# A change to a kernel

A Trainium2 kernel in raw Bass. Each change is traced through the code before it is run; then its result is given, and at the end why.

## The inputs

From the reference program:

~~~python
kernel_name = 'mk_flamingo_gated_d1_seqx_r8_ae8b08'
~~~

The reference program's inputs, by name, type and shape:

~~~text
x: float32 [128, 64, 128]
ctx_1024: float32 [128, 64, 128]
mask_BxS2_ik0: int32 [128, 64]
g_xattn: float32 [1]
g_ffn: float32 [1]
L0_xattn_WQ: float32 [128, 128]
L0_xattn_WK: float32 [128, 128]
L0_xattn_WV: float32 [128, 128]
L0_xattn_WO: float32 [128, 128]
L0_ffn_gate_w: float32 [8, 128]
L0_ffn_gate_b: float32 [8]
L0_ffn_w1: float32 [8, 128, 128]
L0_ffn_b1: float32 [8, 128]
L0_ffn_w3: float32 [8, 128, 128]
L0_ffn_b3: float32 [8, 128]
L0_ffn_w2: float32 [8, 128, 128]
L0_ffn_b2: float32 [8, 128]
L0_ffn_ws1: float32 [256, 128]
L0_ffn_bs1: float32 [256]
L0_ffn_ws3: float32 [256, 128]
L0_ffn_bs3: float32 [256]
L0_ffn_ws2: float32 [128, 256]
L0_ffn_bs2: float32 [128]
~~~

## The kernel

This version passes the check below. Parts that the changes do not touch are left out, as marked.

~~~python
import concourse.bass as bass
from concourse import mybir
from contextlib import ExitStack
BATCH, SEQ, DIM, HEADS = 128, 64, 128, 16
DK = DIM // HEADS
EXPERTS, INTER, TOPK, SHARED = 8, 128, 2, 256
TOKENS = BATCH * SEQ
TILE = 128
TILES = TOKENS // TILE
UT = 2
UNITS = TILES // UT
UTOK = UT * TILE
GT = 2 * UT
# ... lines 14 to 16 left out
SCORE_SCALE = float(DK) ** -0.5
HG = 4
VW = 2 * DK + 2
ROW = DIM + 2
ETILE = 256
REGION = TOKENS + ETILE
SPARE = EXPERTS * REGION
ETILES = (TOPK * TOKENS // ETILE + EXPERTS - 1 + 1) // 2 * 2
SPARES = ETILES - TOPK * TOKENS // ETILE
PADS = EXPERTS + SPARES
WROW = 3 * INTER + 2 + DIM
SLOTS = 8
CG = 4
class At:
    def __init__(self, it, k):
        self.n = it * 2 + k
        self.half = it + k // 2
        self.par = k % 2
        self.known = isinstance(it, int)
    def exists(self):
        return (not self.known) or 0 <= self.n < UNITS
    def later_than(self, m):
        return (not self.known) or self.n >= m
class Links:
    def __init__(self, engine, sem):
        self.engine, self.sem, self.count, self.base = engine, sem, 0, 0
    def done(self, ins):
        ins.then_inc(self.sem, 1)
        self.count += 1
    def wait(self, apart=False):
# ... lines 47 to 50 left out
def wait_apart(engine, *waits):
    for s, v in waits:
        engine.wait_ge(s, v)
    engine.nop(nofuse=True)
# ... lines 55 to 59 left out
def build_program(nc, x, ctx_in, mask, g_xattn, g_ffn, wq, wk, wv, wo, gate_w, gate_b, experts,
                  ws1, bs1, ws3, bs3, ws2, bs2, consts, dest_rows, pad_rows, out):
    f32, bf16, i32, u32 = mybir.dt.float32, mybir.dt.bfloat16, mybir.dt.int32, mybir.dt.uint32
# ... lines 63 to 68 left out
    results = nc.dram_tensor("expert_results", [TOPK * TOKENS + PADS * ETILE, DIM], f32, kind="Internal").ap()
    ctx = ExitStack()
    with ctx:
# ... lines 72 to 75 left out
        X = sb("X", [128, TILES, DIM])
        X2T = sb("X2T", [128, TOKENS])
        CST = sb("CST", [128, consts.shape[1]])
        DEST = sb("DEST", [128, TOPK, TILES], i32)
# ... lines 80 to 84 left out
        ident, hmask, iota8, base8, tri8, iota_tiles = (
            at[n] for n in ("ident", "hmask", "iota8", "base8", "tri8", "iota_tiles"))
        IB = sb("IB", [128, 128], bf16)
        TRI = sb("TRI", [128, SEQ], bf16)
        RANK = sb("RANK", [128, 128], bf16)
        ONES = sb("ONES", [128, 128], bf16)
        TG = sb("TG", [128, 2])
        NM = sb("NM", [128, TILES])
        CARRY = sb("CARRY", [128, GT + 1, EXPERTS], bf16)
        WQ, WK, WV, WO = (sb(n, [128, DIM]) for n in ("WQ", "WK", "WV", "WO"))
# ... lines 95 to 97 left out
        WS2 = sb("WS2", [128, SHARED // 128, DIM])
        BS = sb("BS", [128, 2, SHARED // 128])
        BS2 = sb("BS2", [128, DIM])
        BANKS = ctx.enter_context(nc.psum_tensor("BANKS", [128, 8, 512], f32))
        PS = [BANKS[:, i, :] for i in range(8)]
        with ExitStack() as own:
            MI = own.enter_context(nc.sbuf_tensor("MI", [TILES, TILE], i32))
            MF = own.enter_context(nc.sbuf_tensor("MF", [TILES, TILE], f32))
# ... lines 106 to 108 left out
            loads = [(CST[:, :], consts), (DEST[:, :, :], dest_rows), (MI[:, :], mask_rows),
                     (G2[:, 0:1], g_xattn.partition_broadcast(128)), (G2[:, 1:2], g_ffn.partition_broadcast(128)),
                     (WQ[:, :], wq), (WK[:, :], wk), (WV[:, :], wv), (WO[:, :], wo), (GW[:, :], gate_w),
# ... lines 112 to 121 left out
            def _(act):
# ... lines 123 to 125 left out
                nc.scalar.activation(TG[:, :], G2[:, :], ACT.Tanh).then_inc(setup, 1)
            @block.vector
            def _(dve):
                dve.wait_ge(loaded, 16 * len(loads))
                nc.vector.tensor_scalar(MF[:, :], MI[:, :], 0.0, None, ALU.is_equal).then_inc(mask_float, 1)
                for dst, name in ((IB, "ident"), (TRI, "tri"), (RANK, "rank"), (ONES, "ones")):
# ... lines 132 to 136 left out
            def _(pe):
                pe.wait_ge(loaded, 16 * len(loads))
                pe.wait_ge(mask_float, 1)
                nc.tensor.transpose(PS[0][:, 0:TILES], MF[:, :], ident[0:TILES, 0:TILES]).then_inc(mask_turned, 1)
# ... lines 141 to 143 left out
        with ExitStack() as own:
            def sa(name, shape, dt=f32):
                return own.enter_context(nc.sbuf_tensor(name, shape, dt))
            C = sa("C", [128, 2, UT, DIM])
            XN = sa("XN", [128, 2, UT, DIM])
            ST1, ST2 = sa("ST1", [128, UT, 6]), sa("ST2", [128, UT, 6])
            MV1, MV2 = sa("MV1", [128, UT, 2]), sa("MV2", [128, UT, 2])
            RS1, RS2, VE1, VE2 = (sa(n, [128, UT]) for n in ("RS1", "RS2", "VE1", "VE2"))
            RM1 = sa("RM1", [128, UT])
            HALFNEG, EPSV = sa("HALFNEG", [128, UT]), sa("EPSV", [128, UT])
            XCT = sa("XCT", [128, 2, UTOK])
            QT = sa("QT", [128, 2 * UT, SEQ])
            KB = sa("KB", [128, 2 * UT, HG, SEQ])
            MP = sa("MP", [128, 2, UT, SEQ], bf16)
            MX = sa("MX", [128, HG, 8])
            P = sa("P", [128, 2, HG, 512])
            PT = sa("PT", [128, 2, 512])
            VX = sa("VX", [128, 2, 2, UT, HEADS // 2, VW])
            R = sa("R", [128, UT * 8, 2])
            A = sa("A", [128, UT, DIM])
            AT = sa("AT", [128, UTOK])
            X2 = sa("X2", [128, GT, DIM])
            X2G = sa("X2G", [128, GT * TILE])
            LG = sa("LG", [128, GT, EXPERTS])
            M8 = sa("M8", [128, GT, 8])
            I8 = sa("I8", [128, GT, 8], u32)
            IF = sa("IF", [128, GT, TOPK])
            OH = sa("OH", [128, GT, TOPK, EXPERTS])
            OHS = sa("OHS", [128, GT, EXPERTS], bf16)
            NL = sa("NL", [128, GT, EXPERTS + TOPK])
            EX = sa("EX", [128, GT, EXPERTS + TOPK])
            Z, RZ = sa("Z", [128, GT]), sa("RZ", [128, GT])
            RB = sa("RB", [128, GT, EXPERTS])
            OP = sa("OP", [128, GT, TOPK, EXPERTS])
            PF = sa("PF", [128, GT, TOPK])
            IDX = sa("IDX", [128, TOPK, GT], i32)
            STAGE = sa("STAGE", [128, TOPK, GT, ROW])
            S, T, M0, M1 = PS[0:4], PS[4:6], PS[6], PS[7]
            x_in = [sem("x_in0"), sem("x_in1")]
            c_in = [sem("c_in0"), sem("c_in1")]
            (consts_a, stat1, xn_done, mp_done, xc_ready, xc_out, qk_ready, qk_out, v_ready, v_out, s_ready,
             sub_done, exp_done, t_ready, pt_out, pv_ready, norm_done, at_ready, at_out,
             wo_ready, resid, stat2, rs2_done, xn2_done, x2t_ready, x2t_out, x2t_saved, logits_ready, logits_used,
             nl_done, e_done, w_done, oh_done, rank_ready, rank_used, idx_done, stage_x, stage_dest, scattered,
             dve_own, pool_own) = (sem(n) for n in (
                 "consts_a", "stat1", "xn_done", "mp_done", "xc_ready", "xc_out", "qk_ready", "qk_out",
                 "v_ready", "v_out", "s_ready", "sub_done", "exp_done", "t_ready", "pt_out", "pv_ready", "norm_done", "at_ready", "at_out", "wo_ready", "resid", "stat2", "rs2_done",
                 "xn2_done", "x2t_ready", "x2t_out", "x2t_saved", "logits_ready", "logits_used", "nl_done", "e_done",
                 "w_done", "oh_done", "rank_ready", "rank_used", "idx_done", "stage_x", "stage_dest", "scattered",
# ... lines 193 to 214 left out
            def tiles_of(u):
                return bass.ds(u.n * UT, UT)
            @block.sync
            def _(sp):
                def load_x(u):
                    sp.dma_start(X[:, tiles_of(u), :], x_tiles[:, tiles_of(u), :]).then_inc(x_in[u.par], 16)
                def load_c(u):
                    sp.dma_start(C[:, u.par, :, :], ctx_tiles[:, tiles_of(u), :]).then_inc(c_in[u.par], 16)
# ... lines 223 to 226 left out
                def step(it, k):
                    e, f, i, u, w, v, y = around(it, k)
                    f2 = At(it, k + 3)
                    if f2.exists() and f2.later_than(2):
                        sp.wait_ge(x_in[f.par], 16 * (f.half + 1))
                        load_x(f2)
                    if f2.exists() and f2.later_than(2):
                        sp.wait_ge(xc_ready, f.n + 1)
                        load_c(f2)
                    if v.exists() and v.par:
                        sp.wait_ge(x2t_out, v.n + 1)
                        sp.dma_start(X2T[:, bass.ds(v.half * (GT * TILE), GT * TILE)], X2G[:, :]).then_inc(x2t_saved, 16)
# ... lines 239 to 241 left out
            def _(pe):
                pe.wait_ge(consts_a, 3)
                def scores(i, pair):
                    for g in pair:
                        nc.tensor.matmul(S[g][:, :], IB[:, :], spread(MP[:, i.par, :, :], 2, HG), start=True, stop=False,
                                         skip_group_check=True)
                    for t in range(UT):
                        for g in pair:
                            for b in range(2):
                                rows = slice(32 * g, 32 * g + 32)
                                last = nc.tensor.matmul(
                                    S[g][SEQ * b:SEQ * b + SEQ, t * HG * SEQ:(t + 1) * HG * SEQ], QT[rows, 2 * t + b, :],
                                    KB[rows, 2 * t + b, :, :], start=False, stop=(t == 1), tile_position=(32 * g, SEQ * b),
                                    skip_group_check=True)
                    last.then_inc(s_ready, 1)
                def turn_p(u, g):
                    if u.later_than(1) or g >= 2:
                        pe.wait_ge(pt_out, u.n * 4 + g - 1)
                    for c in range(4):
                        last = nc.tensor.transpose(T[g % 2][:, 128 * c:128 * c + 128],
                                                   P[:, u.par, g, 128 * c:128 * c + 128], ident)
                    last.then_inc(t_ready, 1)
                def p_v(u, g):
                    pe.wait_ge(pt_out, u.n * 4 + g + 1)
                    for t in range(UT):
                        for jp in range(2):
                            o = (t * 8 + g * 2 + jp) * VW
                            for b in range(2):
                                c = (2 * t + jp) * 128 + SEQ * b
                                last = nc.tensor.matmul(M0[SEQ * b:SEQ * b + SEQ, o:o + VW], PT[:, g % 2, c:c + SEQ],
# ... lines 272 to 292 stand in the diff
                    if v.exists():
                        pe.wait_ge(xn2_done, v.n + 1)
                        if not w.exists():
                            pe.wait_ge(x2t_out, v.n)
                        for t in range(UT):
                            last = nc.tensor.transpose(T[0][:, UTOK + t * TILE:UTOK + (t + 1) * TILE], X2[:, v.par * UT + t, :], ident)
                        last.then_inc(x2t_ready, 1)
                    if i.exists():
# ... lines 301 to 306 stand in the diff
                        nc.tensor.matmul(M0[:, 0:GT * EXPERTS], ONES[:, :], CARRY[:, 0:GT, :], start=False,
                                         stop=True).then_inc(rank_ready, 1)
                    if v.exists() and v.par:
                        pe.wait_ge(x2t_out, v.n + 1)
                        for t in range(GT):
                            last = nc.tensor.matmul(M0[:, t * EXPERTS:(t + 1) * EXPERTS], X2G[:, t * TILE:(t + 1) * TILE],
                                                    GW[:, :], start=True, stop=True)
# ... lines 314 to 369 stand in the diff
                def copy(dst, src):
                    return nc.scalar.activation(dst, src, ACT.Copy)
# ... lines 372 to 377 stand in the diff
                        act.wait_ge(nl_done, y.half + 1)
                        nc.scalar.activation(EX[:, :, :], NL[:, :, :], ACT.Exp).then_inc(e_done, 1)
                    if w.exists():
                        act.wait_ge(at_ready, w.n + 1)
                        if v.exists():
                            act.wait_ge(x2t_ready, v.n + 1)
                        copy(AT[:, :], T[0][:, 0:UTOK]).then_inc(at_out, 1)
                    if v.exists():
                        act.wait_ge(x2t_ready, v.n + 1)
# ... lines 387 to 421 stand in the diff
                        if v.later_than(2):
# ... lines 423 to 429 stand in the diff
                own_v = Links(dve, dve_own)
                for p in range(2):
                    own_v.done(nc.vector.memset(VX[:, p, :, :, :, :].rearrange("p b t h c -> p (b t h c)"), 0.0))
                own_v.wait()
                for j in range(2):
                    for p in range(2):
                        ins = nc.vector.memset(VX[SEQ * j:SEQ * j + SEQ, p, :, :, :, 2 * DK + j:2 * DK + j + 1].rearrange("p b t h c -> p (b t h) c"), 1.0)
                        if p == 1:
                            ins.then_inc(consts_a, 1)
                        else:
                            own_v.done(ins)
                own_v.wait()
                nc.vector.memset(EPSV[:, :], EPS)
                nc.vector.memset(HALFNEG[:, :], -0.5).then_inc(consts_a, 1)
                def statistics(rows, st, mv, done):
                    for t in range(UT):
                        last = nc.vector.bn_stats(st[:, t, :], rows[t])
                    own_v.done(last)
                    own_v.wait(apart=True)
                    for t in range(UT):
                        last = nc.vector.bn_aggr(mv[:, t, :], st[:, t, :])
                    last.then_inc(done, 1)
                def take_logits(w):
                    g1 = w.half + 1
                    dve.wait_ge(logits_ready, g1)
                    nc.vector.tensor_tensor(LG[:, :, :], M0[:, 0:GT * EXPERTS].rearrange("p (t e) -> p t e", t=GT),
                                            spread(GB[:, :], 1, GT), ALU.add).then_inc(logits_used, 1)
                def choose(w):
                    g1 = w.half + 1
                    wait_apart(dve, (logits_used, g1))
                    for t in range(GT):
                        ins = nc.vector.max(M8[:, t, :], LG[:, t, :])
                    own_v.done(ins)
# ... lines 463 to 465 left out
                    nc.vector.tensor_tensor(NL[:, :, EXPERTS:], M8[:, :, 0:TOPK], M8[:, :, 0:1].broadcast_to([128, GT, TOPK]),
                                            ALU.subtract).then_inc(nl_done, 1)
                    for t in range(GT):
                        ins = nc.vector.max_index(I8[:, t, :], M8[:, t, :], LG[:, t, :])
                    own_v.done(ins)
                    own_v.wait()
                    own_v.done(nc.vector.tensor_copy(IF[:, :, :], I8[:, :, 0:TOPK]))
                    own_v.wait()
                    own_v.done(nc.vector.tensor_tensor(OH[:, :, :, :], spread(spread(iota8, 1, TOPK), 1, GT),
                                                       spread(IF[:, :, :], 3, EXPERTS), ALU.is_equal))
                    own_v.wait()
                    own_v.done(nc.vector.tensor_tensor(OHS[:, :, :], OH[:, :, 0, :], OH[:, :, 1, :], ALU.add))
                    own_v.wait()
                    for t in range(GT):
                        ins = nc.vector.tensor_tensor(CARRY[:, t + 1, :], CARRY[:, t, :], OHS[:, t, :], ALU.add)
                        if t < GT - 1:
                            own_v.done(ins)
                            own_v.wait()
                    ins.then_inc(oh_done, 1)
                def take_ranks(w):
                    g1 = w.half + 1
                    dve.wait_ge(rank_ready, g1)
                    nc.vector.tensor_tensor(RB[:, :, :], M0[:, 0:GT * EXPERTS].rearrange("p (t e) -> p t e", t=GT),
                                            spread(base8, 1, GT), ALU.add).then_inc(rank_used, 1)
                def place(w):
                    g1 = w.half + 1
                    dve.wait_ge(e_done, g1)
                    own_v.done(nc.vector.reduce_sum(Z[:, :], EX[:, :, 0:EXPERTS], AX.X))
                    own_v.wait()
                    own_v.done(nc.vector.reciprocal(RZ[:, :], Z[:, :]))
                    own_v.wait()
                    if w.later_than(2):
                        dve.wait_ge(scattered, 16 * TOPK * GT * w.half)
                    nc.vector.scalar_tensor_tensor(
                        out=STAGE[:, :, :, DIM].rearrange("p s t -> p t s"), in0=EX[:, :, EXPERTS:], scalar=TG[:, 1:2],
                        in1=spread(RZ[:, :], 2, TOPK), op0=ALU.mult, op1=ALU.mult).then_inc(w_done, 1)
                    own_v.done(nc.vector.tensor_copy(CARRY[:, 0, :], CARRY[:, GT, :]))
                    dve.wait_ge(rank_used, g1)
                    own_v.done(nc.vector.tensor_tensor(OP[:, :, :, :], OH[:, :, :, :], spread(RB[:, :, :], 2, TOPK), ALU.mult))
                    own_v.wait()
                    own_v.done(nc.vector.reduce_sum(PF[:, :, :], OP[:, :, :, :], AX.X))
                    own_v.wait()
                    nc.vector.tensor_copy(IDX[:, :, :].rearrange("p s t -> p t s"), PF[:, :, :]).then_inc(idx_done, 1)
                def softmax_shift(i, c):
                    banks = BANKS[:, 2 * c:2 * c + 2, :].rearrange("p g (c k) -> p g c k", c=8)
                    own_v.done(nc.vector.tensor_reduce(out=MX[:, 2 * c:2 * c + 2, :], in_=banks, axis=AX.X, op=ALU.max))
                    own_v.wait()
                    nc.vector.tensor_tensor(P[:, i.par, 2 * c:2 * c + 2, :].rearrange("p g (c k) -> p g c k", c=8), banks,
                                            spread(MX[:, 2 * c:2 * c + 2, :], 3, SEQ), ALU.subtract).then_inc(sub_done, 1)
                def step(it, k):
                    e, f, i, u, w, v, y = around(it, k)
# ... lines 517 to 522 stand in the diff
                        take_ranks(y)
                    if w.exists():
# ... lines 525 to 544 stand in the diff
                            dve.wait_ge(at_ready, u.n)
                        heads = M0[:, 0:UT * 8 * VW].rearrange("p (h c) -> p h c", c=VW)
                        own_v.done(nc.vector.reciprocal(R[:, :, :], heads[:, :, 2 * DK:VW]))
                        own_v.wait()
                        nc.vector.tensor_tensor(
                            A[:, :, :].rearrange("p t (h j c) -> p (t h) j c", j=2, c=DK),
                            heads[:, :, 0:2 * DK].rearrange("p h (j c) -> p h j c", j=2), spread(R[:, :, :], 3, DK),
                            ALU.mult).then_inc(norm_done, 1)
                    if w.exists():
                        dve.wait_ge(rs2_done, w.n + 1)
                        if not w.par and w.later_than(2):
                            dve.wait_ge(stage_x, w.half)
                            dve.wait_ge(x2t_ready, w.n)
                        for t in range(UT):
                            ins = nc.vector.tensor_scalar(
                                X2[:, w.par * UT + t, :], X[:, bass.ds(w.n * UT + t, 1), :], MV2[:, t, 0:1], RS2[:, t:t + 1],
                                ALU.subtract, ALU.mult)
                        ins.then_inc(xn2_done, 1)
                run(dve, step, own_v, DVE_LINKS)
            @block.gpsimd
            def _(pool):
                own_p = Links(pool, pool_own)
                pool.wait_ge(consts_a, 3)
                def rstd(rs, ve, mv):
                    own_p.done(nc.gpsimd.tensor_tensor(ve[:, :], mv[:, :, 1], EPSV[:, :], ALU.add))
                    own_p.wait()
                    return nc.gpsimd.tensor_tensor(rs[:, :], ve[:, :], HALFNEG[:, :], ALU.pow)
                def scatter(y, s):
                    for t in range(GT):
                        nc.gpsimd.indirect_dma_start(
                            routed[:, :], bass.IndirectOffsetOnAxis(ap=IDX[:, s, t:t + 1], axis=0),
                            STAGE[:, s, t, :], None).then_inc(scattered, 16)
                def step(it, k):
                    e, f, i, u, w, v, y = around(it, k)
                    placing = y.exists() and y.par
                    if f.exists():
# ... lines 581 to 596 stand in the diff
                        own_p.wait(apart=True)
                        own_p.done(nc.gpsimd.tensor_tensor(RM1[:, :], RS1[:, :], NM[:, tiles_of(e)], ALU.mult))
                        xn = XN[:, e.par, :, :]
# ... lines 600 to 606 stand in the diff
        with ExitStack() as own:
            def sa(name, shape, dt=f32):
                return own.enter_context(nc.sbuf_tensor(name, shape, dt))
            CNT, CI, NTI, NTF = sa("CNT", [1, EXPERTS]), sa("CI", [1, EXPERTS], i32), sa("NTI", [1, EXPERTS], i32), sa("NTF", [1, EXPERTS])
            CUM8, INC, SKIP = sa("CUM8", [1, EXPERTS, EXPERTS]), sa("INC", [1, EXPERTS]), sa("SKIP", [1, EXPERTS])
            PAST = sa("PAST", [1, ETILES, EXPERTS])
            PSKIP = sa("PSKIP", [1, ETILES, EXPERTS])
            EOF = sa("EOF", [1, ETILES])
            ROF, RO2 = sa("ROF", [1, ETILES]), sa("RO2", [1, ETILES])
            META = sa("META", [1, ETILES, 2], i32)
            XB = sa("XB", [128, SLOTS, 2, 2, ROW])
            WB = sa("WB", [128, SLOTS, 2, WROW])
            XTB = sa("XTB", [128, 2, 2 * ETILE])
            SG = sa("SG", [128, 2, ETILE])
            HT = sa("HT", [128, 2, 2, ETILE])
            YB = sa("YB", [128, 2, 2, DIM])
            YW = sa("YW", [128, 2, 2, 2, DIM])
            SGS = sa("SGS", [128, 2, UTOK])
            HS = sa("HS", [128, 2, 2, UTOK])
            ZB = sa("ZB", [128, UT, DIM])
            TX, H, SH, ZP, YP = PS[0], PS[1:3], PS[3:5], PS[5], PS[6:8]
# ... lines 628 to 653 left out
            def _(sp):
                sp.wait_ge(meta_done, 1)
                for e in range(EXPERTS):
                    count = sp.value_load(CI[0:1, e:e + 1], min_val=0, max_val=TOKENS)
                    sp.dma_start(routed[bass.ds(count + e * REGION, ETILE), :], pad_rows[e * ETILE:(e + 1) * ETILE, :]).then_inc(padded, 16)
                sp.dma_start(routed[SPARE:, :], pad_rows[EXPERTS * ETILE:, :]).then_inc(padded, 16)
                sp.wait_ge(padded, 16 * (EXPERTS + 1))
                def step(it, j):
# ... lines 662 to 666 left out
                    _, places = nc.values_load_multi_w_load_instructions(
                        META[0:1, bass.ds((SLOTS * it + j) * 2, 2), :], engines=[mybir.EngineType.SP], min_val=0,
                        max_val=SPARE + (SPARES - 1) * ETILE, skip_runtime_bounds_check_because=WITHIN)
                    for p in range(2):
                        row, expert = places[2 * p], nc.s_assert_within(
                            places[2 * p + 1], 0, EXPERTS - 1, skip_runtime_bounds_check_because=WITHIN)
                        sp.dma_start(XB[:, b, p, :, :], routed[bass.ds(row, ETILE), :].rearrange("(a p) c -> p a c", p=128)).then_inc(tiles_in[b], 16)
                        sp.dma_start(WB[:, b, p, :], experts[bass.ds(expert * 128, 128), :]).then_inc(tiles_in[b], 16)
                run_b(sp, step)
            @block.tensor
            def _(pe):
                nc.tensor.matmul(PS[7][:, 0:EXPERTS], ONES[:, :], CARRY[:, 0, :], start=True, stop=True).then_inc(count_ready, 1)
                def step(it, j):
# ... lines 680 to 689 left out
                    if has_shared(it, j):
                        if later(it, j, 1):
                            pe.wait_ge(hs_done, 2 * n)
                        cols = X2T[:, bass.ds(n * UTOK, UTOK)]
                        for c in range(2):
                            nc.tensor.matmul(SH[0][:, c * UTOK:(c + 1) * UTOK], WS1[:, c * 128:c * 128 + 128], cols, start=True, stop=True)
                        for c in range(2):
                            last = nc.tensor.matmul(SH[1][:, c * UTOK:(c + 1) * UTOK], WS3[:, c * 128:c * 128 + 128], cols,
                                                    start=True, stop=True)
                        last.then_inc(sh_ready, 1)
                    if is_step(it, j + 1):
# ... lines 701 to 704 left out
                        for p in range(2):
                            for a in range(2):
                                last = nc.tensor.transpose(TX[:, p * ETILE + a * 128:p * ETILE + a * 128 + 128],
                                                           XB[:, b, p, a, 0:DIM], ident)
                        last.then_inc(tx_ready, 1)
                    if later(it, j, 1):
                        for p in range(2):
# ... lines 712 to 714 left out
                            for a in range(2):
                                last = nc.tensor.matmul(YP[p][:, a * DIM:(a + 1) * DIM], HT[:, (j - 1) % 2, p, a * 128:a * 128 + 128],
                                                        WB[:, (j - 1) % SLOTS, p, 256:384], start=True, stop=True)
                            last.then_inc(y_ready, 1)
                        if has_shared(it, j - 1):
# ... lines 720 to 722 left out
                            for t in range(UT):
                                for c in range(2):
                                    last = nc.tensor.matmul(ZP[:, t * DIM:(t + 1) * DIM], HS[:, (j - 1) % 2, c, t * TILE:(t + 1) * TILE],
                                                            WS2[:, c, :], start=(c == 0), stop=(c == 1))
                            last.then_inc(z_ready, 1)
                run_b(pe, step)
            @block.scalar
            def _(act):
                def step(it, j):
# ... lines 732 to 736 left out
                    if has_shared(it, j):
                        act.wait_ge(sh_ready, n + 1)
                        for c in range(2):
                            nc.scalar.activation(SGS[:, c, :], SH[0][:, c * UTOK:(c + 1) * UTOK], ACT.Silu,
                                                 bias=BS[:, 0, c:c + 1]).then_inc(sgs_done, 1)
                    if later(it, j, 1):
# ... lines 743 to 745 left out
                        for p in range(2):
                            act.wait_ge(yb_done, 2 * n - 1 + p)
                            for a in range(2):
                                nc.scalar.activation(YW[:, (j - 1) % 2, p, a, :], YB[:, p, a, :], ACT.Copy,
                                                     scale=XB[:, (j - 1) % SLOTS, p, a, DIM:DIM + 1]).then_inc(yw_done, 1)
                run_b(act, step)
            @block.vector
            def _(dve):
                own_v = Links(dve, meta_own)
                def chain(ins):
                    own_v.done(ins)
# ... lines 757 to 759 left out
                chain(nc.vector.tensor_scalar(NTI[:, :], CI[:, :], float(ETILE - 1), None, ALU.add))
                chain(nc.vector.tensor_scalar(NTI[:, :], NTI[:, :], ETILE.bit_length() - 1, None, ALU.arith_shift_right))
                chain(nc.vector.tensor_copy(NTF[:, :], NTI[:, :]))
                chain(nc.vector.tensor_tensor(CUM8[:, :, :], spread(NTF[:, :], 1, EXPERTS),
                                              tri8[0:1, :].rearrange("p (a b) -> p a b", a=EXPERTS), ALU.mult))
                chain(nc.vector.reduce_sum(INC[:, :], CUM8[:, :, :], AX.X))
                chain(nc.vector.tensor_scalar(SKIP[:, :], NTF[:, :], -float(ETILE), float(REGION), ALU.mult, ALU.add))
                chain(nc.vector.tensor_tensor(PAST[:, :, :], spread(iota_tiles[0:1, :], 2, EXPERTS), spread(INC[:, :], 1, ETILES), ALU.is_ge))
                chain(nc.vector.tensor_tensor(PSKIP[:, :, :], PAST[:, :, :], spread(SKIP[:, :], 1, ETILES), ALU.mult))
                chain(nc.vector.reduce_sum(EOF[:, :], PAST[:, :, :], AX.X))
                chain(nc.vector.reduce_sum(ROF[:, :], PSKIP[:, :, :], AX.X))
                chain(nc.vector.scalar_tensor_tensor(out=RO2[:, :], in0=iota_tiles[0:1, :], scalar=float(ETILE), in1=ROF[:, :],
                                                     op0=ALU.mult, op1=ALU.add))
                chain(nc.vector.tensor_copy(META[:, :, 0], RO2[:, :]))
                nc.vector.tensor_scalar(META[:, :, 1], EOF[:, :], float(EXPERTS - 1), None, ALU.min).then_inc(meta_done, 1)
                def step(it, j):
                    n = SLOTS * it + j
                    if is_step(it, j):
                        for p in range(2):
                            dve.wait_ge(sg_done, 2 * n + p + 1)
                            nc.vector.scalar_tensor_tensor(out=HT[:, j % 2, p, :], in0=H[p][:, ETILE:2 * ETILE], scalar=WB[:, j % SLOTS, p, 385:386],
                                                           in1=SG[:, p, :], op0=ALU.add, op1=ALU.mult).then_inc(ht_done, 1)
                    if has_shared(it, j):
                        for c in range(2):
                            dve.wait_ge(sgs_done, 2 * n + c + 1)
                            nc.vector.scalar_tensor_tensor(out=HS[:, j % 2, c, :], in0=SH[1][:, c * UTOK:(c + 1) * UTOK], scalar=BS[:, 1, c:c + 1],
                                                           in1=SGS[:, c, :], op0=ALU.add, op1=ALU.mult).then_inc(hs_done, 1)
# ... lines 787 to 789 left out
                    if later(it, j, 1):
                        for p in range(2):
# ... lines 792 to 794 left out
                            nc.vector.tensor_tensor(YB[:, p, :, :], YP[p][:, 0:2 * DIM].rearrange("p (a d) -> p a d", a=2),
                                                    spread(WB[:, (j - 1) % SLOTS, p, 386:386 + DIM], 1, 2), ALU.add).then_inc(yb_done, 1)
                        if has_shared(it, j - 1):
# ... lines 798 to 800 left out
                            nc.vector.tensor_tensor(ZB[:, :, :], ZP[:, 0:UT * DIM].rearrange("p (t d) -> p t d", t=UT),
                                                    spread(BS2[:, :], 1, UT), ALU.add).then_inc(zb_done, 1)
                            dve.wait_ge(zb_done, n)
                            here = X[:, bass.ds((n - 1) * UT, UT), :]
                            nc.vector.scalar_tensor_tensor(out=here, in0=ZB[:, :, :], scalar=TG[:, 1:2], in1=here, op0=ALU.mult,
                                                           op1=ALU.add).then_inc(x_done, 1)
                run_b(dve, step)
            @block.gpsimd
            def _(pool):
                def step(it, j):
# ... lines 811 to 814 left out
                    for p in range(2):
                        for a in range(2):
                            wait_apart(pool, (yw_done, 4 * n + 2 * p + a + 1))
                            nc.gpsimd.indirect_dma_start(
                                results[:, :], bass.IndirectOffsetOnAxis(ap=XB[:, b, p, a, DIM + 1:DIM + 2].bitcast(i32), axis=0),
# ... lines 820 to 823 left out
        with ExitStack() as own:
            NB = 4
            YC = own.enter_context(nc.sbuf_tensor("YC", [128, NB, TOPK, CG, DIM], f32))
            YSUM = own.enter_context(nc.sbuf_tensor("YSUM", [128, NB, CG, DIM], f32))
# ... lines 828 to 830 left out
            y_tiles = results[0:TOPK * TOKENS, :].rearrange("(s a p) d -> s p a d", s=TOPK, p=128)
# ... lines 832 to 839 left out
            def _(sp):
                def body(it, b, first):
# ... lines 842 to 844 left out
                    for s in range(TOPK):
                        sp.dma_start(YC[:, b, s, :, :], y_tiles[s, :, bass.ds(n * CG, CG), :]).then_inc(y_in[b], 16)
                run_c(sp, body)
            @block.vector
            def _(dve):
                def body(it, b, first):
# ... lines 851 to 854 left out
                    nc.vector.tensor_tensor(YSUM[:, b, :, :], YC[:, b, 0, :, :], YC[:, b, 1, :, :], ALU.add).then_inc(ysum_done, 1)
                    dve.wait_ge(ysum_done, n + 1)
                    here = X[:, bass.ds(n * CG, CG), :]
                    nc.vector.tensor_tensor(here, here, YSUM[:, b, :, :], ALU.add).then_inc(out_ready, 1)
                run_c(dve, body)
            @block.scalar
            def _(act):
                def body(it, b, first):
                    n = it * NB + b
                    act.wait_ge(out_ready, n + 1)
                    act.dma_start(out_tiles[:, bass.ds(n * CG, CG), :], X[:, bass.ds(n * CG, CG), :]).then_inc(stored, 16)
# ... lines 866 to 868 left out
CONST_WIDTHS = (("ident", 128), ("hmask", HG), ("iota8", EXPERTS), ("base8", EXPERTS), ("tri8", EXPERTS * EXPERTS),
                ("iota_tiles", ETILES), ("tri", SEQ), ("rank", 128), ("ones", 128))
def shape_constants(np):
    p = np.arange(128)
    tables = {
        "ident": np.eye(128),
        "hmask": (p[:, None] // DK) % HG == np.arange(HG)[None, :],
# ... lines 876 to 879 left out
        "tri": np.where(np.arange(SEQ)[None, :] > p[:, None] % SEQ, NEG, 0.0),
# ... lines 881 to 884 left out
    dest = np.arange(TOPK)[None, :, None] * TOKENS + np.arange(TILES)[None, None, :] * TILE + p[:, None, None]
    pad = np.zeros((PADS * ETILE, ROW), np.float32)
    pad.view(np.int32)[:, DIM + 1] = TOPK * TOKENS + np.arange(PADS * ETILE)
    return consts, dest.astype(np.int32), pad
def kernel(**inputs):
# ... lines 890 to 895 left out
    experts = np.concatenate([w("w1").transpose(0, 2, 1), w("w3").transpose(0, 2, 1), w("w2").transpose(0, 2, 1),
                              w("b1")[:, :, None], w("b3")[:, :, None],
                              np.broadcast_to(w("b2")[:, None, :], (EXPERTS, 128, DIM))], axis=2).reshape(EXPERTS * 128, WROW)
    arrays = {
        "x": inputs["x"], "ctx_in": inputs["ctx_1024"], "mask": inputs["mask_BxS2_ik0"], "g_xattn": inputs["g_xattn"],
        "g_ffn": inputs["g_ffn"], "wq": inputs["L0_xattn_WQ"], "wk": inputs["L0_xattn_WK"], "wv": inputs["L0_xattn_WV"],
        "wo": inputs["L0_xattn_WO"], "gate_w": w("gate_w").T, "gate_b": w("gate_b"), "experts": experts,
# ... lines 903 to 916 left out
~~~

## The check

Each version is built for the chip and then run in the instruction-level simulator with its race detector on. The run must end, and the outputs must be finite and agree with the reference within bounds. A version can fail by a data race, a semaphore race, a deadlock, NaN or inf, wrong values, a read of memory that it has not written, or a refusal by the build. The simulator fills memory that was never written with NaN and refuses most reads of bytes that still belong to an earlier tile.

## Change 1, to the kernel above

~~~diff
--- before.py
+++ after.py
@@ -272,21 +272,18 @@
                                                         VX[:, u.par, b, t, 2 * g + jp, :], start=True, stop=True,
                                                         tile_position=(0, SEQ * b))
                     return last
-                def m0_free(v, y, w):
-                    if v.exists() and v.par:
-                        pe.wait_ge(logits_used, v.half + 1)
-                    if y.exists() and y.par:
-                        pe.wait_ge(rank_used, y.half + 1)
                 def step(it, k):
                     e, f, i, u, w, v, y = around(it, k)
                     if i.exists():
-                        pe.wait_ge(qk_out, i.n + 1)
+                        pe.wait_ge(qk_out, 2 * (i.n + 1))
                         pe.wait_ge(mp_done, i.n + 1)
                         if i.later_than(1):
                             pe.wait_ge(sub_done, 2 * i.n - 1)
                         scores(i, (0, 1))
                     if w.exists():
                         pe.wait_ge(norm_done, w.n + 1)
+                        if i.exists():
+                            pe.wait_ge(v_out, 4 * (i.n + 1))
                         for t in range(UT):
                             last = nc.tensor.transpose(T[0][:, t * TILE:(t + 1) * TILE], A[:, t, :], ident)
                         last.then_inc(at_ready, 1)
@@ -301,6 +298,14 @@
                         if i.later_than(1):
                             pe.wait_ge(sub_done, 2 * i.n)
                         scores(i, (2, 3))
+                    if f.exists():
+                        pe.wait_ge(xn_done, f.n + 1)
+                        pe.wait_ge(c_in[f.par], 16 * (f.half + 1))
+                        for t in range(UT):
+                            nc.tensor.transpose(M1[:, t * TILE:(t + 1) * TILE], XN[:, f.par, t, :], ident)
+                        for t in range(UT):
+                            last = nc.tensor.transpose(M1[:, UTOK + t * TILE:UTOK + (t + 1) * TILE], C[:, f.par, t, :], ident)
+                        last.then_inc(xc_ready, 1)
                     if y.exists() and y.par:
                         pe.wait_ge(oh_done, y.half + 1)
                         nc.tensor.matmul(M0[:, 0:GT * EXPERTS], RANK[:, :], OHS[:, :, :], start=True, stop=False)
@@ -314,56 +319,40 @@
                         last.then_inc(logits_ready, 1)
                     if w.exists():
                         pe.wait_ge(at_out, w.n + 1)
-                        if i.exists():
-                            pe.wait_ge(v_out, 4 * (i.n + 1))
+                        if v.exists() and v.par:
+                            pe.wait_ge(logits_used, v.half + 1)
+                        if y.exists() and y.par:
+                            pe.wait_ge(rank_used, y.half + 1)
                         for t in range(UT):
-                            last = nc.tensor.matmul(M1[:, t * DIM:(t + 1) * DIM], AT[:, t * TILE:(t + 1) * TILE], WO[:, :],
+                            last = nc.tensor.matmul(M0[:, UTOK + t * DIM:UTOK + (t + 1) * DIM], AT[:, t * TILE:(t + 1) * TILE], WO[:, :],
                                                     start=True, stop=True)
                         last.then_inc(wo_ready, 1)
-                    if f.exists():
-                        pe.wait_ge(xn_done, f.n + 1)
-                        pe.wait_ge(c_in[f.par], 16 * (f.half + 1))
-                        m0_free(v, y, w)
-                        for t in range(UT):
-                            nc.tensor.transpose(M0[:, t * TILE:(t + 1) * TILE], XN[:, f.par, t, :], ident)
-                        for t in range(UT):
-                            last = nc.tensor.transpose(M0[:, UTOK + t * TILE:UTOK + (t + 1) * TILE], C[:, f.par, t, :], ident)
-                        last.then_inc(xc_ready, 1)
                     if u.exists():
                         if v.exists():
                             pe.wait_ge(x2t_out, v.n + 1)
-                        if w.exists():
-                            pe.wait_ge(at_out, w.n + 1)
                         pe.wait_ge(exp_done, u.n * 2 + 1)
                         turn_p(u, 0)
                         turn_p(u, 1)
-                    if u.exists():
-                        pe.wait_ge(exp_done, u.n * 2 + 2)
-                        if f.exists():
-                            pe.wait_ge(xc_out, f.n + 1)
-                        else:
-                            m0_free(v, y, w)
-                        p_v(u, 0)
-                        turn_p(u, 2)
                     if f.exists():
                         pe.wait_ge(xc_out, f.n + 1)
-                        if w.exists():
-                            pe.wait_ge(resid, w.n + 1)
-                        elif f.later_than(1):
-                            pe.wait_ge(v_out, 4 * f.n)
                         nc.tensor.matmul(M1[:, 0:UTOK], WQ[:, :], XCT[:, 0, :], start=True, stop=True)
                         nc.tensor.matmul(M1[:, UTOK:2 * UTOK], WK[:, :], XCT[:, 1, :], start=True, stop=True).then_inc(qk_ready, 1)
                     if u.exists():
+                        pe.wait_ge(exp_done, u.n * 2 + 2)
+                        if w.exists():
+                            pe.wait_ge(resid, w.n + 1)
+                        p_v(u, 0)
+                        turn_p(u, 2)
                         p_v(u, 1)
                         turn_p(u, 3)
                         p_v(u, 2)
-                        p_v(u, 3).then_inc(pv_ready, 1)
                     if f.exists():
-                        pe.wait_ge(qk_out, f.n + 1)
                         for t in range(UT):
-                            last = nc.tensor.matmul(M1[:, t * DIM:(t + 1) * DIM], XCT[:, 1, t * TILE:(t + 1) * TILE], WV[:, :],
+                            last = nc.tensor.matmul(T[0][:, t * DIM:(t + 1) * DIM], XCT[:, 1, t * TILE:(t + 1) * TILE], WV[:, :],
                                                     start=True, stop=True)
                         last.then_inc(v_ready, 1)
+                    if u.exists():
+                        p_v(u, 3).then_inc(pv_ready, 1)
                 run(pe, step)
             @block.scalar
             def _(act):
@@ -372,6 +361,15 @@
                 def p_out(u, g):
                     act.wait_ge(t_ready, u.n * 4 + g + 1)
                     copy(PT[:, g % 2, :], T[g % 2][:, :]).then_inc(pt_out, 1)
+                def soften(i, c):
+                    act.wait_ge(sub_done, 2 * i.n + c + 1)
+                    nc.scalar.activation(P[:, i.par, 2 * c:2 * c + 2, :], P[:, i.par, 2 * c:2 * c + 2, :], ACT.Exp,
+                                         scale=SCORE_SCALE).then_inc(exp_done, 1)
+                def masked_k(heads):
+                    for h in heads:
+                        ins = nc.scalar.activation(KB[:, :, h, :], M1[:, UTOK:2 * UTOK].rearrange("p (s k) -> p s k", k=SEQ),
+                                                   ACT.Copy, scale=hmask[:, h:h + 1])
+                    ins.then_inc(qk_out, 1)
                 def step(it, k):
                     e, f, i, u, w, v, y = around(it, k)
                     if y.exists() and y.par:
@@ -387,35 +385,30 @@
                         if not v.par and v.later_than(2):
                             act.wait_ge(x2t_saved, 16 * v.half)
                         copy(X2G[:, v.par * UTOK:(v.par + 1) * UTOK], T[0][:, UTOK:2 * UTOK]).then_inc(x2t_out, 1)
+                    if i.exists():
+                        soften(i, 0)
                     if f.exists():
                         act.wait_ge(xc_ready, f.n + 1)
-                        copy(XCT[:, :, :], M0[:, :]).then_inc(xc_out, 1)
+                        copy(XCT[:, :, :], M1[:, :]).then_inc(xc_out, 1)
                     if u.exists():
                         p_out(u, 0)
                         p_out(u, 1)
+                    if f.exists():
+                        act.wait_ge(qk_ready, f.n + 1)
+                        copy(QT[:, :, :], M1[:, 0:UTOK])
                     if u.exists():
                         p_out(u, 2)
                     if f.exists():
-                        act.wait_ge(qk_ready, f.n + 1)
-                        copy(QT[:, :, :], M1[:, 0:UTOK])
-                        for h in range(HG):
-                            ins = nc.scalar.activation(KB[:, :, h, :], M1[:, UTOK:2 * UTOK].rearrange("p (s k) -> p s k", k=SEQ),
-                                                       ACT.Copy, scale=hmask[:, h:h + 1])
-                        ins.then_inc(qk_out, 1)
+                        masked_k((0, 1))
                     if u.exists():
                         p_out(u, 3)
-                    def soften(c):
-                        act.wait_ge(sub_done, 2 * i.n + c + 1)
-                        nc.scalar.activation(P[:, i.par, 2 * c:2 * c + 2, :], P[:, i.par, 2 * c:2 * c + 2, :], ACT.Exp,
-                                             scale=SCORE_SCALE).then_inc(exp_done, 1)
-                    if i.exists():
-                        soften(0)
                     if f.exists():
+                        masked_k((2, 3))
                         act.wait_ge(v_ready, f.n + 1)
                         for b in range(2):
                             for j in range(2):
                                 copy(VX[SEQ * j:SEQ * j + SEQ, f.par, b, :, :, DK * j:DK * j + DK],
-                                     M1[SEQ * b:SEQ * b + SEQ, 0:UT * DIM].rearrange("p (t h c) -> p t h c", t=UT, c=16)
+                                     T[0][SEQ * b:SEQ * b + SEQ, 0:UT * DIM].rearrange("p (t h c) -> p t h c", t=UT, c=16)
                                      [:, :, :, DK * j:DK * j + DK]).then_inc(v_out, 1)
                     if v.exists() and v.par:
                         act.wait_ge(xn2_done, v.n + 1)
@@ -423,7 +416,7 @@
                             act.wait_ge(scattered, 16 * TOPK * GT * v.half)
                         copy(STAGE[:, :, :, 0:DIM], spread(X2[:, :, :], 1, TOPK)).then_inc(stage_x, 1)
                     if i.exists():
-                        soften(1)
+                        soften(i, 1)
                 run(act, step)
             @block.vector
             def _(dve):
@@ -517,6 +510,9 @@
                     if i.exists():
                         dve.wait_ge(s_ready, 2 * i.n + 1)
                         softmax_shift(i, 0)
+                    if e.exists():
+                        wait_apart(dve, (x_in[e.par], 16 * (e.half + 1)), *[(xn_done, e.n)] * e.later_than(1))
+                        statistics([X[:, bass.ds(e.n * UT + t, 1), :] for t in range(UT)], ST1, MV1, stat1)
                     if v.exists() and v.par:
                         take_logits(v)
                     if y.exists() and y.par:
@@ -525,20 +521,17 @@
                         dve.wait_ge(wo_ready, w.n + 1)
                         here = X[:, tiles_of(w), :]
                         nc.vector.scalar_tensor_tensor(
-                            out=here, in0=M1[:, 0:UT * DIM].rearrange("p (t d) -> p t d", t=UT), scalar=TG[:, 0:1], in1=here,
-                            op0=ALU.mult, op1=ALU.add).then_inc(resid, 1)
+                            out=here, in0=M0[:, UTOK:UTOK + UT * DIM].rearrange("p (t d) -> p t d", t=UT), scalar=TG[:, 0:1],
+                            in1=here, op0=ALU.mult, op1=ALU.add).then_inc(resid, 1)
                         wait_apart(dve, (resid, w.n + 1))
                         statistics([X[:, bass.ds(w.n * UT + t, 1), :] for t in range(UT)], ST2, MV2, stat2)
-                    if e.exists():
-                        wait_apart(dve, (x_in[e.par], 16 * (e.half + 1)), *[(xn_done, e.n)] * e.later_than(1))
-                        statistics([X[:, bass.ds(e.n * UT + t, 1), :] for t in range(UT)], ST1, MV1, stat1)
+                    if i.exists():
+                        dve.wait_ge(s_ready, 2 * i.n + 2)
+                        softmax_shift(i, 1)
                     if v.exists() and v.par:
                         choose(v)
                     if y.exists() and y.par:
                         place(y)
-                    if i.exists():
-                        dve.wait_ge(s_ready, 2 * i.n + 2)
-                        softmax_shift(i, 1)
                     if u.exists():
                         dve.wait_ge(pv_ready, u.n + 1)
                         if u.later_than(1):
@@ -581,16 +574,6 @@
                         wait_apart(pool, *[(s_ready, 2 * f.n - 2)] * f.later_than(2))
                         nc.gpsimd.tensor_tensor(MP[:, f.par, :, :], spread(TRI[:, :], 1, UT), spread(NM[:, tiles_of(f)], 2, SEQ),
                                                 ALU.mult).then_inc(mp_done, 1)
-                    if placing:
-                        if y.later_than(2):
-                            pool.wait_ge(scattered, 16 * TOPK * GT * y.half)
-                        nc.gpsimd.tensor_copy(STAGE[:, :, :, DIM + 1].bitcast(i32), DEST[:, :, bass.ds(y.half * GT, GT)]).then_inc(stage_dest, 1)
-                        wait_apart(pool, (stage_dest, y.half + 1), (stage_x, y.half + 1), (w_done, y.half + 1),
-                                   (idx_done, y.half + 1))
-                        scatter(y, 0)
-                    if w.exists():
-                        pool.wait_ge(stat2, w.n + 1)
-                        rstd(RS2, VE2, MV2).then_inc(rs2_done, 1)
                     if e.exists():
                         pool.wait_ge(stat1, e.n + 1)
                         own_p.done(rstd(RS1, VE1, MV1))
@@ -600,7 +583,16 @@
                         own_p.done(nc.gpsimd.tensor_tensor(xn, X[:, tiles_of(e), :], spread(MV1[:, :, 0], 2, DIM), ALU.subtract))
                         own_p.wait()
                         nc.gpsimd.tensor_tensor(xn, xn, spread(RM1[:, :], 2, DIM), ALU.mult).then_inc(xn_done, 1)
+                    if w.exists():
+                        pool.wait_ge(stat2, w.n + 1)
+                        rstd(RS2, VE2, MV2).then_inc(rs2_done, 1)
                     if placing:
+                        if y.later_than(2):
+                            pool.wait_ge(scattered, 16 * TOPK * GT * y.half)
+                        nc.gpsimd.tensor_copy(STAGE[:, :, :, DIM + 1].bitcast(i32), DEST[:, :, bass.ds(y.half * GT, GT)]).then_inc(stage_dest, 1)
+                        wait_apart(pool, (stage_dest, y.half + 1), (stage_x, y.half + 1), (w_done, y.half + 1),
+                                   (idx_done, y.half + 1))
+                        scatter(y, 0)
                         scatter(y, 1)
                 run(pool, step, own_p, POOL_LINKS)
                 pool.wait_ge(scattered, 16 * TOPK * GT * GROUPS)
~~~

### Trace

1. The hunks, in order.
- PE: `m0_free` goes. The `qk_out` target becomes `2 * (i.n + 1)`, and `v_out` guards the `T[0]` transposes of w.
- PE: the f transposes move to `M1` (bank 7), ahead of rank and logits.
- PE: WO moves to `M0[:, 256:512]` (bank 6) with `logits_used`/`rank_used` waits. QK follows `turn_p(u, 1)`. V goes to `T[0][:, 0:256]` (bank 4), before `p_v(u, 3)`.
- ACT: `soften` and `masked_k` become helpers; `masked_k` runs twice and each run increments `qk_out`. `soften(i, 0)` moves up. XCT reads `M1` and VX reads `T[0]`.
- DVE: the e statistics move up, the residual reads `M0`, and `softmax_shift(i, 1)` precedes `choose`/`place`.
- Pool: the order becomes e, w, placing.

2. Unit offsets; `around` is left out, so they come from the uses.
- SP loads `f2 = At(it, k + 3)` into `C[:, f2.par]` after `xc_ready` of f, so f is k+1.
- QT has one buffer. Scores(i) come before the QK of f in the same PE step, so i = f-1.
- P has two buffers. `softmax_shift(i, ...)` fills `P[:, i.par]` while `turn_p(u, ...)` reads `P[:, u.par]`, and PE waits `exp_done` 2u+2 in a step whose `soften(i, 1)` comes last on ACT. Hence u = i-1.
- `at_ready, u.n` and `x2t_ready, w.n` give w = u-1 and v = w-1.
- Therefore f = u+2, and `f.par == u.par`.

3. `qk_out` counts. Each f gives two increments, so unit 0 ends at 2, unit 1 at 4 and unit 31 at 64. Scores(i) wait for 2(i+1). The QT copy and both head pairs precede the second increment on ACT's FIFO, and no other printed wait uses the old count. Closed.

4. Bank 7. Does the f transpose overwrite QK of unit f-1 while ACT still reads it? In unit 5's step f = 6, and scores(5) have already waited `qk_out` 12, the last `masked_k` of unit 5. QK of f then waits `xc_out, f.n + 1`, after the XCT read. With f = 0 nothing came before. Closed.

5. Bank 6. Rank and logits use columns 0:32, WO uses 256:512, and `p_v` uses 0:288 (2*8*18).
- The overlap of WO and `p_v` in 256:288 is met by `pe.wait_ge(resid, w.n + 1)` before `p_v(u, 0)`.
- The next step waits `norm_done, w.n + 1` before it touches `M0`. DVE reading logits while PE writes WO into the same bank is stopped by the new `logits_used` and `rank_used` waits.
- In the tail w is gone, with v = 31 and then y = 31. Rank waits `oh_done`, which follows `logits_used` in `choose`. Closed.

6. Can XN be overwritten too early, now that Pool handles e before `stat2`? For e = 2, i = 0, DVE's statistics follow `softmax_shift(0, 0)`, which needs `s_ready` 1. That needs `qk_out` 2, which follows `xc_ready` of unit 0, the last read of `XN[:, 0]`. `stat1` carries that order to Pool. Closed.

7. Waiting cycles in a middle step.
- PE: scores 0/1, AT, X2T, scores 2/3, XC; ACT passes AT and X2G, then `soften(i, 0)` after DVE's first shift.
- WO needs `at_out` and the DVE reads of logits or ranks; these come before DVE's wait on `wo_ready`.
- PE gives `turn_p` 0/1, then QK; ACT takes `p_out` 0/1, then QT. `p_v(u, 0)` needs `pt_out` 4u+1 and `turn_p(u, 2)` the same; ACT's `p_out(u, 2)` follows QT, and `p_out(u, 3)` follows the first `masked_k`.
- Pool produces `rs2_done` before it waits for placing. No cycle appears.

8. Bank 4 in a middle step. V writes `T[0]` after `p_v(u, 2)`, which waited `pt_out` 4u+3, so `p_out(u, 2)` has read the bank. The next AT transpose waits `v_out, 4 * (i.n + 1)`. That chain holds while w exists.

9. Bank 4 at the start: what guards `turn_p(0, 0)` at i = 1, u = 0, w absent? The V of unit 1 was put into `T[0]` in the previous step, and ACT reads it after the last `masked_k`. The `v_out` wait stands inside `if w.exists():` and is skipped.
- In this step PE's waits before it are `qk_out` 4, met before the VX copies; `sub_done` 1 and 2, from DVE; `mp_done` 2 and `xn_done` 3, from Pool; `c_in[0]` 32, from SP's load; and `exp_done` 1, from `soften(0, 0)`, also before those copies.
- `xc_out` 3 would cover them through ACT's FIFO, but it comes only after `turn_p(u, 1)`. So PE may write bank 4 while ACT reads it. The Trainium skill's PSUM page says a TensorE write against a ScalarE read in one bank and quadrant collides and is not arbitrated by the hardware.

10. VX in every step with u and f. PE now issues:
`last.then_inc(v_ready, 1)`
and only then
`p_v(u, 3).then_inc(pv_ready, 1)`.
ACT waits only `v_ready, f.n + 1` and writes `VX[SEQ * j:..., f.par, b, :, :, ...]`, all eight head pairs. `p_v(u, 3)` reads `VX[:, u.par, b, t, 6 + jp, :]`. With u = 0 and f = 2 both index parity 0.
- Does `pt_out` 4u+4 close this? It lets PE start `p_v(u, 3)` after ACT's `p_out(u, 3)`, but nothing makes the later VX copies wait for PE to finish.
- Does `v_ready` close it? The Trainium skill's TensorE page has matmuls completing in program order, so `v_ready` covers `p_v(u, 2)` and not `p_v(u, 3)`, which comes later. ACT does not wait on `pv_ready`.
- The removed order had all of `p_v` before V, and so covered this read. Heads 6 and 7 of unit u may be replaced by unit u+2's values while they are read.

11. Remaining: the new operands are legal. ACT and DVE read PSUM in f32, the matmul outputs stay within a bank, and each moved buffer has a writer. No SBUF growth.

12. Two unordered pairs remain: bank 4 at the first u, possible by schedule, and VX at every u with f, where no wait on any schedule joins the write to the read. Both appear about the same time, in the step of u = 0, and no deadlock comes before them. The forecast is a data race, with the VX overwrite as its firmest ground.

Verdict before the run: it fails with a data race (chance of passing: 4 in 100).

### Result

The version failed with a data race.

~~~text
PsumBankConflict: PSUM bank conflict (core 0): PE WRITE(BANKS) and the earlier Activation READ(BANKS) both use PSUM bank 4, partitions 0-31, and nothing orders them: the earlier instruction is Activation instruction #29 and engine PE is only synchronized with Activation instructions through #27.
Prior Instruction I-1638 : ACT Activation out=[dt.float32@VX_set+74312:[[1152, 64], [18, 16], [1, 8]]] in=[dt.float32@BANKS_set+2056:[[4096, 64], [16, 16], [1, 8]], 0, 1, 0] func=ActivationFunctionType.Copy  update:S[v_out]++1
Current Instruction I-301 :  PE Matmult wait:S[exp_done]>=1 out=[dt.float32@BANKS_set+2048:[[4096, 128], [1, 128]]] in=[dt.float32@CST_set:[[604, 128], [1, 128]], dt.float32@P_set:[[4096, 128], [1, 128]]] start_tensor_calc=True stop_tensor_calc=True is_transpose=True tile_size=(128, 128) tile_position=(0, 0) 
~~~

## Trying a fix

Step 9 found this: bank 4 is `T[0]`, instruction #29 is a VX copy (`v_out`), and I-301 is `turn_p(0, 0)` behind `exp_done` 1. The first u needs its own `v_out` wait. Step 10's VX overwrite remains; `p_v(u, 3)` must precede `v_ready`.

~~~diff
--- before.py
+++ after.py
@@ -331,4 +331,6 @@
                         if v.exists():
                             pe.wait_ge(x2t_out, v.n + 1)
+                        if i.exists() and not w.exists():
+                            pe.wait_ge(v_out, 4 * (i.n + 1))
                         pe.wait_ge(exp_done, u.n * 2 + 1)
                         turn_p(u, 0)
@@ -347,4 +349,5 @@
                         turn_p(u, 3)
                         p_v(u, 2)
+                        p_v(u, 3).then_inc(pv_ready, 1)
                     if f.exists():
                         for t in range(UT):
@@ -352,6 +355,4 @@
                                                     start=True, stop=True)
                         last.then_inc(v_ready, 1)
-                    if u.exists():
-                        p_v(u, 3).then_inc(pv_ready, 1)
                 run(pe, step)
             @block.scalar
~~~

At u = 0 the wait for `v_out` 8 covers all four copies of unit 1, whose `v_ready` PE gave a step earlier, so it cannot lock. With `p_v(u, 3)` first, `v_ready` covers every read of VX. `p_out(u, 3)` needs only `qk_ready`, already given, so no cycle arises. The other banks and buffers appear ordered; an unprinted line of `around` or `run` is the remaining risk. Chance of passing: 90 in 100.

The patched version passed the check.

The run confirms that the added wait and the move of `p_v(u, 3)` together pass the check, though the patched version was not run on a chip; neither was tried alone, so the VX half rests on the code. The patch cures both faults and gives up V's place before `p_v(u, 3)`. The forecast's "needs only `qk_ready`" is false: `p_out(u, 3)` also waits `t_ready` 4u+4, from `turn_p(u, 3)`. No printed line shows another place to mend.

## Why change 1 failed

The message states the simulator's rule for this pair: a PE write and an earlier Activation read in the same bank and partitions need an order between them. The bytes overlap too: the reported read takes columns from 8 up to 256 of the bank and the write fills 0:128, so the copy could also take transposed P in place of V. Before the change V lay in `M1`, so `turn_p` never met the VX reads in its bank. The Trainium skill's PSUM page agrees for a chip: a TensorE write and a ScalarE read overlapping in one bank and quadrant raise `PSUM_COLLISION` and spoil the read. Such an overlap is possible there; not run.

The trace in hindsight. Step 9 decided it: it named the bank, the unit 1 read, `turn_p(0, 0)` and the skipped wait.

Step 12 is false in its ranking: "possible by schedule" for bank 4, and "the VX overwrite as its firmest ground". Step 9's pair has no joining wait either, and in PE order `turn_p(u, 0)` precedes `p_v(u, 3)`; the reported pair is bank 4.

Step 10's VX overlap is a second fault by the code, which no run reported, since the check stopped earlier. The patched version lacks it: `p_v(u, 3)` again precedes the V matmuls, so `v_ready` covers it. Step 10's "Heads 6 and 7" is false: the index `2 * g + jp` of VX counts head pairs, so at g = 3 these are pairs 6 and 7, heads 12 to 15.

Step 2 inferred the offsets with `around` left out; the message's pair, unit 1's copy against `turn_p` of u = 0, agrees with them.

To carry over. When a pipeline change moves an intermediate into a PSUM bank shared with other stages, check that a wait, direct or through a chain, orders the reader before the bank's next writer in the first steps too, where the stage holding the usual wait may not exist. When a matmul group is moved past a signal, check what that signal still covers.
